# A change to a kernel

A Trainium2 kernel in Tile for eight cores. Each change is traced through the code before it is run; then its result is given, and at the end why.

## The inputs

From the reference program:

~~~python
kernel_name = 'mk_decoder_postln_d1_seqx_r8_faa8b7'
~~~

The reference program's inputs, by name, type and shape, before any split over the cores:

~~~text
x: bfloat16 [8, 256, 128]
ctx_1024: bfloat16 [8, 256, 128]
L0_attn_ln_w: bfloat16 [128]
L0_attn_ln_b: bfloat16 [128]
L0_attn_W_in: bfloat16 [128, 580]
L0_attn_dt_bias: bfloat16 [4]
L0_attn_A_log: bfloat16 [4]
L0_attn_D: bfloat16 [4]
L0_attn_rms_w: bfloat16 [256]
L0_attn_W_out: bfloat16 [256, 128]
L0_xattn_Wq: bfloat16 [128, 128]
L0_xattn_bq: bfloat16 [128]
L0_xattn_Wk: bfloat16 [128, 128]
L0_xattn_bk: bfloat16 [128]
L0_xattn_Wv: bfloat16 [128, 128]
L0_xattn_bv: bfloat16 [128]
L0_xattn_Wo: bfloat16 [128, 128]
L0_xattn_bo: bfloat16 [128]
L0_ffn_gate_kernel: bfloat16 [128, 8]
L0_ffn_w0: bfloat16 [8, 128, 512]
L0_ffn_w1: bfloat16 [8, 128, 512]
L0_ffn_wo: bfloat16 [8, 512, 128]
~~~

## The kernel

This version passes the check below.

~~~python
import numpy as np
import ml_dtypes
from concourse import bass, mybir
F32 = mybir.dt.float32
BF16 = mybir.dt.bfloat16
AF = mybir.ActivationFunctionType
ALU = mybir.AluOpType
PSUM = bass.MemoryType.PSUM
def input_shard_spec():
    return {
        "x": (("core_a", "core_b", "hbm"), None, None),
        "ctx_1024": (("core_a", "core_b", "hbm"), None, None),
    }
C_ID, C_SL, C_U, C_NG, C_HM, C_HB, C_TB, C_TC, C_END = 0, 128, 256, 384, 512, 516, 532, 788, 1044
def _consts():
    c = np.zeros((128, C_END), np.float32)
    i = np.arange(128)
    c[:, C_ID:C_ID + 128] = np.eye(128)
    c[:, C_SL:C_SL + 128] = i[:, None] > i[None, :]
    c[:, C_U:C_U + 128] = i[:, None] <= i[None, :]
    c[:, C_NG:C_NG + 128] = -30000.0 * (i[:, None] > i[None, :])
    t = np.arange(256, dtype=np.float32)
    inv = (1.0 / 10000.0 ** (np.arange(0, 16, 2, dtype=np.float32) / 16.0)).astype(np.float32)
    ang = t[None, :] * inv[:, None]
    cos = np.ones((32, 256), np.float32)
    sin = np.zeros((32, 256), np.float32)
    cos[0:16:2] = np.cos(ang)
    cos[1:16:2] = np.cos(ang)
    sin[0:16:2] = -np.sin(ang)
    sin[1:16:2] = np.sin(ang)
    c[:, C_TB:C_TB + 256] = 0.5 * np.concatenate([cos, sin, cos, sin], 0)
    c[:, C_TC:C_TC + 256] = 0.5 * np.concatenate([cos, cos, sin, sin], 0)
    for j in range(4):
        c[:, C_HM + j] = ((i // 8) % 4) == j
    c[:, C_HB:C_HB + 16] = (i[:, None] // 8) == np.arange(16)[None, :]
    return c.astype(ml_dtypes.bfloat16)
def kernel(tc, ins, outs):
    nc = tc.nc
    V, S, G, T, SP = nc.vector, nc.scalar, nc.gpsimd, nc.tensor, nc.sync
    out = outs[0]
    ctab = nc.inline_tensor(_consts(), name="ktab")
    with tc.sbuf_pool(name="sb", bufs=1) as sb:
        def st(shape, dt, name):
            return sb.tile(shape, dt, name=name)
        _ms = tc.manual_schedule()
        _ms.__enter__()
        x_sb = st([128, 2, 128], BF16, "x_sb")
        cst = st([128, C_END], BF16, "cst")
        WX = st([128, 580], BF16, "WX")
        lnw = st([128, 1], BF16, "lnw")
        lnb = st([128, 1], BF16, "lnb")
        brow = st([128, 260], BF16, "brow")
        e0 = st([128, 128], BF16, "e0")
        alog = st([128, 4], BF16, "alog")
        dsk = st([128, 4], BF16, "dsk")
        ctx = st([128, 2, 128], BF16, "ctx")
        wr = st([128, 4, 128], BF16, "wr")
        bq = st([128, 1], BF16, "bq")
        bk = st([128, 1], BF16, "bk")
        boc = st([128, 1], BF16, "boc")
        rmsw = st([128, 2], BF16, "rmsw")
        wout = st([128, 2, 128], BF16, "wout")
        gate = st([128, 8], BF16, "gate")
        w0 = st([128, 8, 512], BF16, "w0")
        w1 = st([128, 8, 512], BF16, "w1")
        wo = st([128, 8, 4, 128], BF16, "wo")
        def col(v):
            return v[:].rearrange("(p a) -> p a", a=1)
        def row(v):
            return v[:].rearrange("(a p) -> a p", a=1)
        V.memset(brow[:], 0.0)
        SP.dma_start(out=x_sb[:], in_=ins["x"][0].rearrange("(t p) d -> p t d", p=128))
        S.dma_start(out=WX[:], in_=ins["L0_attn_W_in"][:, :])
        SP.dma_start(out=cst[:, 0:C_TB], in_=ctab[:, 0:C_TB])
        S.dma_start(out=alog[:], in_=ins["L0_attn_A_log"][:].partition_broadcast(128))
        SP.dma_start(out=lnw[:], in_=col(ins["L0_attn_ln_w"]))
        S.dma_start(out=lnb[:], in_=col(ins["L0_attn_ln_b"]))
        SP.dma_start(out=brow[0:1, 0:4], in_=row(ins["L0_attn_dt_bias"]))
        SP.dma_start(out=cst[:, C_TB:], in_=ctab[:, C_TB:])
        SP.dma_start(out=dsk[:], in_=ins["L0_attn_D"][:].partition_broadcast(128))
        SP.dma_start(out=ctx[:], in_=ins["ctx_1024"][0].rearrange("(t p) d -> p t d", p=128))
        for i, nm in enumerate(("Wk", "Wv", "Wq", "Wo")):
            SP.dma_start(out=wr[:, i, :], in_=ins["L0_xattn_" + nm][:, :])
        SP.dma_start(out=wout[:], in_=ins["L0_attn_W_out"][:, :].rearrange("(c p) d -> p c d", p=128))
        SP.dma_start(out=rmsw[:], in_=ins["L0_attn_rms_w"][:].rearrange("(c p) -> p c", p=128))
        SP.dma_start(out=bk[:], in_=col(ins["L0_xattn_bk"]))
        SP.dma_start(out=brow[0:1, 4:132], in_=row(ins["L0_xattn_bv"]))
        SP.dma_start(out=bq[:], in_=col(ins["L0_xattn_bq"]))
        SP.dma_start(out=gate[:], in_=ins["L0_ffn_gate_kernel"][:, :])
        SP.dma_start(out=brow[0:1, 132:260], in_=row(ins["L0_xattn_bo"]))
        SP.dma_start(out=boc[:], in_=col(ins["L0_xattn_bo"]))
        for q in range(4):
            e2 = slice(2 * q, 2 * q + 2)
            SP.dma_start(out=w0[:, e2, :], in_=ins["L0_ffn_w0"][e2].rearrange("e d f -> d e f"))
            SP.dma_start(out=w1[:, e2, :], in_=ins["L0_ffn_w1"][e2].rearrange("e d f -> d e f"))
            SP.dma_start(out=wo[:, e2], in_=ins["L0_ffn_wo"][e2].rearrange("e (p c) d -> p e c d", p=128))
        ident = cst[:, C_ID:C_ID + 128]
        SLm = cst[:, C_SL:C_SL + 128]
        Um = cst[:, C_U:C_U + 128]
        NGm = cst[:, C_NG:C_NG + 128]
        ones = st([128, 128], BF16, "ones")
        V.memset(ones[:], 1.0)
        wz = st([128, 512], BF16, "wz")
        V.memset(wz[:], 0.0)
        nhalf = st([128, 2], F32, "nhalf")
        V.memset(nhalf[:], -0.5)
        ebase = st([128, 4], F32, "ebase")
        V.memset(ebase[:], float(np.float32(np.e)))
        V.memset(e0[:], 0.0)
        V.memset(e0[0:1, :], 1.0)
        mean1 = st([128, 128], BF16, "mean1")
        V.memset(mean1[:], 1.0 / 128)
        Vt = st([128, 2, 16, 9], BF16, "Vt")
        V.memset(Vt[:], 1.0)
        warm = st([128, 4], F32, "warm")
        S.activation(out=warm[:, 0:1], in_=nhalf[:, 0:1], func=AF.Softplus)
        def powh(dst, src):
            G.tensor_tensor(out=dst, in0=src, in1=nhalf[:, 0:dst.shape[1]], op=ALU.pow)
        bsts = {}
        def ln_a(src, eps, nm):
            bst = st([128, 6], F32, nm + "_st")
            mv = st([128, 2], F32, nm + "_mv")
            rs = st([128, 1], F32, nm + "_rs")
            V.bn_stats(out=bst[:], in_=src)
            V.bn_aggr(out=mv[:], in_=bst[:])
            V.tensor_scalar(out=rs[:], in0=mv[:, 1:2], scalar1=eps, scalar2=None, op0=ALU.add)
            powh(rs[:], rs[:])
            return mv, rs
        def norm(dst, src, mv, rs):
            V.tensor_scalar(out=dst, in0=src, scalar1=mv[:, 0:1], scalar2=rs[:], op0=ALU.subtract, op1=ALU.mult)
        OT = st([128, 2, 128], BF16, "OT")
        QT = st([128, 2, 128], BF16, "QT")
        Kx = st([128, 4, 256], BF16, "Kx")
        x1b = st([128, 2, 128], BF16, "x1b")
        y1 = st([128, 2, 128], F32, "y1")
        wT = st([128, 4, 128], BF16, "wT")
        Gc = st([128, 8], F32, "Gc")
        Gcb = st([128, 8], BF16, "Gcb")
        WG = st([128, 8], BF16, "WG")
        lgx = st([128, 2, 8], F32, "lgx")
        y1T = st([128, 2, 128], F32, "y1T")
        mv2, rs2 = [None, None], [None, None]
        isq8 = float(1.0 / np.sqrt(np.float32(8.0)))
        with tc.psum_pool(name="pP", bufs=1) as pP, tc.sbuf_pool(name="mw", bufs=4) as mw:
            pools = {}
            pAm = tc.psum_pool(name="pA", bufs=1)
            pools["a"] = pAm.__enter__()
            def ps(bank, shape, dt=F32, name="p"):
                return (pools["a"] if bank in "ABCD" else pP).tile(shape, dt, tag="bank" + bank, name=name)
            hTp = ps("A", [128, 256], BF16, "hTp")
            dtp = ps("B", [128, 2, 4], F32, "dtp")
            bcp = ps("C", [128, 2, 256], F32, "bcp")
            xp = ps("D", [128, 2, 256], F32, "xp")
            zp = ps("E", [128, 2, 256], F32, "zp")
            sg = [None, None, ps("F", [128, 4, 128], F32, "sg2")]
            def pe_warm(bank, n):
                w_ = ps(bank, [128, 512], F32, "wup")
                for _ in range(n):
                    T.matmul(w_[:], lhsT=ones[:], rhs=wz[:], start=True, stop=True)
            pe_warm("H", 8)
            bst = st([128, 2, 6], F32, "l1_st")
            mv1 = st([128, 2, 2], F32, "l1_mv")
            rs1 = st([128, 2], F32, "l1_rs")
            for t in range(2):
                V.bn_stats(out=bst[:, t, :], in_=x_sb[:, t, :])
            for t in range(2):
                V.bn_aggr(out=mv1[:, t, :], in_=bst[:, t, :])
            V.tensor_scalar(out=rs1[:], in0=mv1[:, :, 1], scalar1=1e-6, scalar2=None, op0=ALU.add)
            powh(rs1[:], rs1[:])
            aneg = st([128, 4], F32, "aneg")
            G.tensor_tensor(out=aneg[:], in0=ebase[:], in1=alog[:], op=ALU.pow)
            b_lhs = st([128, 2, 128], BF16, "b_lhs")
            for i in range(2):
                wsl = WX[:, 512 + 32 * i:544 + 32 * i]
                pr = wsl.rearrange("p (a b) -> p a b", b=2)
                if i == 0:
                    dst = b_lhs[:, 0, :].rearrange("p (r s k) -> p s r k", r=2, s=2)
                else:
                    dst = b_lhs[:, 1, :].rearrange("p (s r k) -> p s r k", r=2, s=2)
                V.tensor_copy(out=dst[:, 0], in_=wsl.unsqueeze(1).to_broadcast([128, 2, 32]))
                dsw = dst[:, 1].rearrange("p r (a b) -> p r a b", b=2)
                for b in range(2):
                    V.tensor_copy(out=dsw[:, :, :, b], in_=pr[:, :, 1 - b].unsqueeze(1).to_broadcast([128, 2, 16]))
            x2x = st([128, 2, 128], F32, "x2x")
            S.activation(out=x2x[:], in_=x_sb[:], func=AF.Copy, scale=2.0)
            xn = st([128, 2, 128], BF16, "xn")
            hT = st([128, 256], BF16, "hT")
            for t in range(2):
                V.tensor_scalar(out=xn[:, t, :], in0=x_sb[:, t, :], scalar1=mv1[:, t, 0:1], scalar2=rs1[:, t:t + 1],
                                op0=ALU.subtract, op1=ALU.mult)
                T.transpose(hTp[:, t * 128:(t + 1) * 128], xn[:, t, :], ident)
            V.tensor_scalar(out=hT[:], in0=hTp[:], scalar1=lnw[:], scalar2=lnb[:], op0=ALU.mult, op1=ALU.add)
            sg[0] = ps("A", [128, 4, 128], F32, "sg0")
            for t in range(2):
                T.matmul(dtp[:, t, :], lhsT=hT[:, t * 128:(t + 1) * 128], rhs=WX[:, 576:580], start=True, stop=False)
                T.matmul(dtp[:, t, :], lhsT=e0[:], rhs=brow[:, 0:4], start=False, stop=True)
            for i in range(2):
                T.matmul(bcp[:, i, :], lhsT=b_lhs[:, i, :], rhs=hT[:], start=True, stop=True)
            for t in range(2):
                T.matmul(xp[:, t, :], lhsT=hT[:, t * 128:(t + 1) * 128], rhs=WX[:, 256:512], start=True, stop=True)
            for c in range(2):
                T.matmul(zp[:, c, :], lhsT=WX[:, c * 128:(c + 1) * 128], rhs=hT[:], start=True, stop=True)
            dt = st([128, 2, 4], F32, "dt")
            S.activation(out=dt[:], in_=dtp[:], func=AF.Softplus)
            S.activation(out=warm[:, 1:2], in_=nhalf[:, 0:1], func=AF.Exp)
            sg[1] = ps("B", [128, 4, 128], F32, "sg1")
            ab = st([128, 2, 4], BF16, "ab")
            V.scalar_tensor_tensor(out=ab[:], in0=dt[:], scalar=-1.0, in1=aneg[:].unsqueeze(1).to_broadcast([128, 2, 4]),
                                   op0=ALU.mult, op1=ALU.mult)
            AU = st([128, 2, 4, 128], BF16, "AU")
            for t in range(2):
                V.tensor_tensor(out=AU[:, t], in0=Um.unsqueeze(1).to_broadcast([128, 4, 128]),
                                in1=ab[:, t, :].unsqueeze(2).to_broadcast([128, 4, 128]), op=ALU.mult)
            dth = st([128, 2, 4], F32, "dth")
            V.tensor_scalar(out=dth[:], in0=dt[:], scalar1=0.5, scalar2=None, op0=ALU.mult)
            idD = st([128, 4, 128], BF16, "idD")
            dskf = st([128, 4], F32, "dskf")
            G.tensor_scalar(out=dskf[:], in0=dsk[:], scalar1=0.5, scalar2=None, op0=ALU.mult)
            for h in range(4):
                G.tensor_scalar(out=idD[:, h, :], in0=ident, scalar1=dskf[:, h:h + 1], scalar2=None, op0=ALU.mult)
            woutw = st([128, 2, 128], BF16, "woutw")
            for c in range(2):
                G.tensor_scalar(out=woutw[:, c, :], in0=wout[:, c, :], scalar1=rmsw[:, c:c + 1], scalar2=16.0,
                                op0=ALU.mult, op1=ALU.mult)
            hmf = st([128, 4], F32, "hmf")
            bkm = st([128, 4], F32, "bkm")
            G.tensor_copy(out=hmf[:], in_=cst[:, C_HM:C_HM + 4])
            G.tensor_scalar(out=bkm[:], in0=hmf[:], scalar1=bk[:], scalar2=None, op0=ALU.mult)
            identf = st([128, 128], F32, "identf")
            G.tensor_copy(out=identf[:], in_=ident)
            for i in range(2):
                T.matmul(sg[i][:], lhsT=ident, rhs=NGm.unsqueeze(1).to_broadcast([128, 4, 128]), start=True, stop=False)
                T.matmul(sg[i][:], lhsT=SLm, rhs=AU[:, i], start=False, stop=True)
            tb = st([128, 2, 256], BF16, "tb")
            S.activation(out=tb[:], in_=bcp[:], func=AF.Tanh, scale=0.5)
            PBC = st([128, 2, 256], BF16, "PBC")
            V.scalar_tensor_tensor(out=PBC[:], in0=tb[:], scalar=1.0, in1=bcp[:], op0=ALU.add, op1=ALU.mult)
            V.tensor_tensor(out=PBC[:], in0=PBC[:], in1=cst[:, C_TB:C_TB + 512].rearrange("p (a b) -> p a b", a=2), op=ALU.mult)
            gp = ps("C", [128, 3, 128], F32, "gp")
            T.matmul(gp[:, 0, :], lhsT=PBC[:, 0, 0:128], rhs=PBC[:, 1, 0:128], start=True, stop=True)
            T.matmul(gp[:, 1, :], lhsT=PBC[:, 0, 128:256], rhs=PBC[:, 1, 128:256], start=True, stop=True)
            T.matmul(gp[:, 2, :], lhsT=PBC[:, 0, 0:128], rhs=PBC[:, 1, 128:256], start=True, stop=True)
            T.matmul(sg[2][:], lhsT=SLm, rhs=ab[:, 0, :].unsqueeze(2).to_broadcast([128, 4, 128]), start=True, stop=False)
            T.matmul(sg[2][:], lhsT=ones[:], rhs=AU[:, 1], start=False, stop=True)
            pe_warm("A", 2)
            tx = st([128, 2, 256], BF16, "tx")
            tz = st([128, 2, 256], BF16, "tz")
            sz = st([128, 2, 256], BF16, "sz")
            Px = st([128, 2, 256], BF16, "Px")
            Xc = st([128, 2, 256], BF16, "Xc")
            L = st([128, 3, 4, 128], BF16, "L")
            M = st([128, 3, 4, 128], BF16, "M")
            gs = st([128, 2, 128], BF16, "gs")
            S.activation(out=L[:, 0], in_=sg[0][:], func=AF.Exp)
            S.activation(out=tx[:], in_=xp[:], func=AF.Tanh, scale=0.5)
            S.activation(out=tz[:], in_=zp[:], func=AF.Tanh, scale=0.5)
            S.activation(out=L[:, 1], in_=sg[1][:], func=AF.Exp)
            def mkP(t):
                V.scalar_tensor_tensor(out=Px[:, t], in0=tx[:, t], scalar=1.0, in1=xp[:, t], op0=ALU.add, op1=ALU.mult)
                G.tensor_tensor(out=Xc[:, t].rearrange("p (h d) -> p h d", h=4), in0=Px[:, t].rearrange("p (h d) -> p h d", h=4),
                                in1=dth[:, t, :].unsqueeze(2).to_broadcast([128, 4, 64]), op=ALU.mult)
            def mkM(i):
                g_ = gp[:, 0, :] if i == 0 else gs[:, i - 1, :]
                V.tensor_tensor(out=M[:, i], in0=L[:, i], in1=g_.unsqueeze(1).to_broadcast([128, 4, 128]), op=ALU.mult)
            def mkz(t):
                s_ = slice(t * 128, t * 128 + 128)
                V.scalar_tensor_tensor(out=sz[:, :, s_], in0=tz[:, :, s_], scalar=1.0, in1=zp[:, :, s_], op0=ALU.add, op1=ALU.mult)
            mkP(0)
            mkM(0)
            S.copy(out=gs[:], in_=gp[:, 1:3, :])
            S.activation(out=L[:, 2], in_=sg[2][:], func=AF.Exp)
            mkz(0)
            mkP(1)
            wTp = ps("G", [128, 4, 128], BF16, "wTp")
            for i in range(4):
                T.transpose(wTp[:, i, :], wr[:, i, :], ident)
            S.copy(out=wT[:], in_=wTp[:])
            yz = st([128, 2, 2, 128], BF16, "yz")
            sq = st([128, 2, 2, 128], BF16, "sq")
            x1T = st([128, 2, 128], BF16, "x1T")
            yp, op_, ss_, rr = [None] * 2, [None] * 2, [None] * 2, [None] * 2
            def ystage(lt):
                yp[lt] = ps("AF"[lt], [128, 2, 128], F32, f"yp{lt}")
                for h in range(4):
                    dst = yp[lt][64 * (h % 2):64 * (h % 2) + 64, h // 2, :]
                    hs = slice(h * 64, h * 64 + 64)
                    T.matmul(dst, lhsT=Px[:, lt, hs], rhs=idD[:, h, :], start=True, stop=False)
                    if lt == 0:
                        T.matmul(dst, lhsT=Xc[:, 0, hs], rhs=M[:, 0, h, :], start=False, stop=True)
                    else:
                        T.matmul(dst, lhsT=Xc[:, 1, hs], rhs=M[:, 1, h, :], start=False, stop=False)
                        T.matmul(dst, lhsT=Xc[:, 0, hs], rhs=M[:, 2, h, :], start=False, stop=True)
            def yzstage(lt):
                V.tensor_tensor(out=yz[:, lt], in0=sz[:, :, lt * 128:(lt + 1) * 128], in1=yp[lt][:], op=ALU.mult)
                V.tensor_tensor(out=sq[:, lt], in0=yz[:, lt], in1=yz[:, lt], op=ALU.mult)
                ss_[lt] = ps("CA"[lt], [128, 1], F32, f"ss{lt}")
                op_[lt] = ps("BG"[lt], [128, 128], F32, f"op{lt}")
                for c in range(2):
                    T.matmul(ss_[lt][:], lhsT=sq[:, lt, c, :], rhs=ones[:, 0:1], start=(c == 0), stop=(c == 1))
                for c in range(2):
                    T.matmul(op_[lt][:, 0:128], lhsT=yz[:, lt, c, :], rhs=woutw[:, c, :], start=(c == 0), stop=(c == 1))
            def rms(lt):
                rr[lt] = st([128, 1], F32, f"rr{lt}")
                V.tensor_scalar(out=rr[lt][:], in0=ss_[lt][:], scalar1=4e-6 * 256, scalar2=None, op0=ALU.add)
                powh(rr[lt][:], rr[lt][:])
            def y1stage(lt):
                V.scalar_tensor_tensor(out=y1[:, lt, :], in0=op_[lt][:, 0:128], scalar=rr[lt][:], in1=x2x[:, lt, :],
                                       op0=ALU.mult, op1=ALU.add)
            def ln2(lt):
                mv2[lt], rs2[lt] = ln_a(y1[:, lt, :], 1e-5, f"l2{lt}")
            def x1norm(lt):
                norm(x1b[:, lt, :], y1[:, lt, :], mv2[lt], rs2[lt])
            def x1stage(lt):
                x1Tp = ps("AF"[lt], [128, 128], BF16, f"x1Tp{lt}")
                T.transpose(x1Tp[:], x1b[:, lt, :], ident)
                V.tensor_copy(out=x1T[:, lt], in_=x1Tp[:])
            def qstage(lt):
                qp = ps("BG"[lt], [128, 128], F32, f"qp{lt}")
                T.matmul(qp[:], lhsT=wT[:, 2, :], rhs=x1T[:, lt], start=True, stop=True)
                V.tensor_scalar(out=QT[:, lt], in0=qp[:], scalar1=bq[:], scalar2=None, op0=ALU.add)
            ystage(0)
            cTp = ps("H", [128, 256], BF16, "cTp")
            cT = st([128, 256], BF16, "cT")
            for t in range(2):
                T.transpose(cTp[:, t * 128:(t + 1) * 128], ctx[:, t, :], ident)
            S.copy(out=cT[:], in_=cTp[:])
            yzstage(0)
            mkM(1)
            rms(0)
            mkM(2)
            ystage(1)
            mkz(1)
            kp = ps("C", [128, 256], F32, "kp")
            T.matmul(kp[:], lhsT=wT[:, 0, :], rhs=cT[:], start=True, stop=True)
            vp = ps("D", [128, 2, 128], F32, "vp")
            for t in range(2):
                T.matmul(vp[:, t, :], lhsT=cT[:, t * 128:(t + 1) * 128], rhs=wT[:, 1, :], start=True, stop=False)
                T.matmul(vp[:, t, :], lhsT=e0[:], rhs=brow[:, 4:132], start=False, stop=True)
            for j in range(4):
                S.activation(out=Kx[:, j, :], in_=kp[:], func=AF.Identity, scale=hmf[:, j:j + 1], bias=bkm[:, j:j + 1])
            S.copy(out=Vt[:, :, :, 0:8], in_=vp[:].rearrange("p t (h d) -> p t h d", d=8))
            def router_xa(t):
                y1Tp = ps("H", [128, 128], F32, f"y1Tp{t}")
                T.transpose(y1Tp[:], y1[:, t, :], identf[:])
                V.tensor_copy(out=y1T[:, t, :], in_=y1Tp[:])
            def router_xb(t):
                lgp = ps("H", [128, 8], F32, f"lgp{t}")
                T.matmul(lgp[:], lhsT=y1T[:, t, :], rhs=Gc[:], start=True, stop=True)
                V.tensor_scalar(out=lgx[:, t, :], in0=lgp[:], scalar1=rs2[t][:], scalar2=None, op0=ALU.mult)
            y1stage(0)
            ln2(0)
            gm = ps("H", [128, 32], F32, "gm")
            T.matmul(gm[:, 0:8], lhsT=mean1[:], rhs=gate[:], start=True, stop=True)
            pe_warm("E", 2)
            yzstage(1)
            pe_warm("E", 2)
            x1norm(0)
            rms(1)
            x1stage(0)
            pe_warm("E", 1)
            y1stage(1)
            qstage(0)
            pe_warm("E", 1)
            V.tensor_tensor(out=Gc[:], in0=gate[:], in1=gm[:, 0:8], op=ALU.subtract)
            V.tensor_copy(out=Gcb[:], in_=Gc[:])
            ln2(1)
            pAm.__exit__(None, None, None)
            res = st([128, 2, 128], BF16, "res")
            gcount = [0]
            def pg(shape, dt=F32, name="g"):
                gcount[0] += 1
                return ps("GH"[gcount[0] % 2], shape, dt, name)
            xT = st([128, 2, 128], BF16, "xT")
            xe = st([128, 2, 8, 128], BF16, "xe")
            sps, pts, os_ = {}, {}, {}
            def s_unit(u):
                pS = pools["s"]
                t, jj, gg = u // 4, (u // 2) % 2, u % 2
                sps[u] = pS.tile([128, 2, 512], F32, tag="s", bufs=2, name="sp")
                sv = sps[u][:].rearrange("p g (j k q) -> p g j k q", j=2, k=2)
                for ji in range(2):
                    for kt in range(2):
                        for gi in range(2):
                            g, j = 2 * gg + gi, 2 * jj + ji
                            T.matmul(sv[:, gi, ji, kt, :], lhsT=Kx[32 * g:32 * g + 32, j, kt * 128:(kt + 1) * 128],
                                     rhs=QT[32 * g:32 * g + 32, t, :], start=True, stop=True)
            def e_unit(u):
                pts[u] = mw.tile([128, 2, 2, 2, 128], BF16, tag="pt", name="pt")
                S.activation(out=pts[u][:].rearrange("p g j k q -> p g (j k q)"), in_=sps[u][:], func=AF.Exp, scale=isq8)
            def o_unit(u):
                t, jj, gg = u // 4, (u // 2) % 2, u % 2
                if u == 0:
                    oboth = ps("E", [128, 2, 16, 9], F32, "os")
                    os_[0], os_[1] = oboth[:, 0], oboth[:, 1]
                for gi in range(2):
                    for ji in range(2):
                        h = 4 * (2 * gg + gi) + 2 * jj + ji
                        for kt in range(2):
                            T.matmul(os_[t][:, h, :], lhsT=pts[u][:, gi, ji, kt, :], rhs=Vt[:, kt, h, :],
                                     start=(kt == 0), stop=(kt == 1))
            R = {}
            def r0(t):
                rec = st([128, 16], F32, f"rec{t}")
                on = st([128, 16, 8], BF16, f"on{t}")
                V.reciprocal(out=rec[:], in_=os_[t][:, :, 8])
                V.tensor_tensor(out=on[:], in0=os_[t][:, :, 0:8], in1=rec[:].unsqueeze(2).to_broadcast([128, 16, 8]), op=ALU.mult)
                R[t, "on"] = on
            def r0b(t):
                on = R[t, "on"]
                oTp = pg([128, 128], BF16, "oTp")
                T.transpose(oTp[:], on[:].rearrange("p h d -> p (h d)"), ident)
                V.tensor_copy(out=OT[:, t, :], in_=oTp[:])
            def r1(t):
                ap_ = R[t, "ap"] = pg([128, 136], F32, "ap")
                T.matmul(ap_[:, 0:128], lhsT=ident, rhs=x1b[:, t, :], start=True, stop=False)
                T.matmul(ap_[:, 0:128], lhsT=e0[:], rhs=brow[:, 132:260], start=False, stop=False)
                T.matmul(ap_[:, 0:128], lhsT=OT[:, t, :], rhs=wT[:, 3, :], start=False, stop=True)
                T.matmul(ap_[:, 128:136], lhsT=boc[:].to_broadcast([128, 128]), rhs=Gcb[:], start=True, stop=False)
                T.matmul(ap_[:, 128:136], lhsT=OT[:, t, :], rhs=WG[:], start=False, stop=True)
            def r2(t):
                ap_ = R[t, "ap"]
                R[t, "ln"] = ln_a(ap_[:, 0:128], 1e-5, f"l3{t}")
                lgs = R[t, "lgs"] = st([128, 8], F32, f"lgs{t}")
                V.tensor_tensor(out=lgs[:], in0=lgx[:, t, :], in1=ap_[:, 128:136], op=ALU.add)
                m8 = st([128, 8], F32, f"m8{t}")
                V.max(out=m8[:], in_=lgs[:])
                nb = R[t, "nb"] = st([128, 1], F32, f"nb{t}")
                V.tensor_scalar(out=nb[:], in0=m8[:, 0:1], scalar1=m8[:, 1:2], scalar2=0.5, op0=ALU.add, op1=ALU.mult)
                mk = R[t, "mk"] = st([128, 8], F32, f"mk{t}")
                V.tensor_scalar(out=mk[:], in0=lgs[:], scalar1=m8[:, 1:2], scalar2=0.5, op0=ALU.is_ge, op1=ALU.mult)
            def r3(t):
                mv3, rs3 = R[t, "ln"]
                d8 = R[t, "d8"] = st([128, 8], F32, f"d8{t}")
                V.tensor_scalar(out=d8[:], in0=R[t, "lgs"][:], scalar1=R[t, "nb"][:], scalar2=rs3[:], op0=ALU.subtract, op1=ALU.mult)
                x2b = R[t, "x2b"] = st([128, 128], BF16, f"x2b{t}")
                norm(x2b[:], R[t, "ap"][:, 0:128], mv3, rs3)
                xTp = pg([128, 128], BF16, "xTp")
                T.transpose(xTp[:], x2b[:], ident)
                V.tensor_copy(out=xT[:, t, :], in_=xTp[:])
            def r3t(t):
                tg = R[t, "tg"] = st([128, 8], F32, f"tg{t}")
                S.activation(out=tg[:], in_=R[t, "d8"][:], func=AF.Tanh)
            def r4(t):
                cb = R[t, "cb"] = st([128, 8], BF16, f"cb{t}")
                V.scalar_tensor_tensor(out=cb[:], in0=R[t, "tg"][:], scalar=1.0, in1=R[t, "mk"][:], op0=ALU.add, op1=ALU.mult)
            def r5(t, hf):
                cbp = pg([128, 4, 128], F32, "cbp")
                for e in range(4):
                    T.matmul(cbp[:, e, :], lhsT=R[t, "cb"][:, 4 * hf + e:4 * hf + e + 1].to_broadcast([128, 128]), rhs=ident,
                             start=True, stop=True)
                R[t, "cbp", hf] = cbp
            def r6(t, hf):
                V.tensor_tensor(out=xe[:, t, 4 * hf:4 * hf + 4, :], in0=xT[:, t, :].unsqueeze(1).to_broadcast([128, 4, 128]),
                                in1=R[t, "cbp", hf][:], op=ALU.mult)
            def acc_start(t):
                R[t, "acc"] = ps("FE"[t], [128, 128], F32, f"moe{t}")
                T.matmul(R[t, "acc"][:], lhsT=ident, rhs=R[t, "x2b"][:], start=True, stop=False)
            H = {}
            done = [0, 0]
            OFF = (4, 6, 9, 11, 13)
            def m_h1(u):
                t, e = u // 8, u % 8
                H[u, 1] = pools["h"].tile([128, 512], F32, tag="h", bufs=4, name="h1")
                for c in range(4):
                    T.matmul(H[u, 1][:, c * 128:(c + 1) * 128], lhsT=w0[:, e, c::4], rhs=xT[:, t, :], start=True, stop=True)
            def m_h2(u):
                t, e = u // 8, u % 8
                H[u, 2] = pools["h"].tile([128, 512], F32, tag="h", bufs=4, name="h2")
                for c in range(4):
                    T.matmul(H[u, 2][:, c * 128:(c + 1) * 128], lhsT=w1[:, e, c::4], rhs=xe[:, t, e, :], start=True, stop=True)
            def m_silu(u):
                sl = H[u, "sl"] = mw.tile([128, 512], BF16, tag="sl", name="sl")
                S.activation(out=sl[:], in_=H[u, 1][:], func=AF.Silu)
            def m_mul(u):
                it = H[u, "it"] = mw.tile([128, 512], BF16, tag="it", name="it")
                if u in OFF:
                    h2s = mw.tile([128, 512], BF16, tag="h2s", bufs=2, name="h2s")
                    S.copy(out=h2s[:], in_=H[u, 2][:])
                    G.tensor_tensor(out=it[:], in0=H[u, "sl"][:], in1=h2s[:], op=ALU.mult)
                else:
                    V.tensor_tensor(out=it[:], in0=H[u, "sl"][:], in1=H[u, 2][:], op=ALU.mult)
            def m_wo(u):
                t, e = u // 8, u % 8
                for c in range(4):
                    T.matmul(R[t, "acc"][:], lhsT=H[u, "it"][:, c * 128:(c + 1) * 128], rhs=wo[:, e, c, :],
                             start=False, stop=(done[t] == 7 and c == 3))
                done[t] += 1
            def fin_a(t):
                R[t, "ln4"] = ln_a(R[t, "acc"][:], 1e-5, f"l4{t}")
            def fin_b(t):
                norm(res[:, t, :], R[t, "acc"][:], *R[t, "ln4"])
            pSm = tc.psum_pool(name="pS", bufs=1, reuse_waits="tile")
            pools["s"] = pSm.__enter__()
            s_unit(0)
            s_unit(1)
            e_unit(0)
            T.matmul(gm[:, 8:16], lhsT=wr[:, 3, :], rhs=Gcb[:], start=True, stop=True)
            V.tensor_copy(out=WG[:], in_=gm[:, 8:16])
            router_xa(0)
            x1norm(1)
            x1stage(1)
            router_xb(0)
            qstage(1)
            for u in range(8):
                if u:
                    e_unit(u)
                if u == 4:
                    r0b(0)
                if u == 5:
                    r1(0)
                    r2(0)
                if u + 2 < 8:
                    s_unit(u + 2)
                o_unit(u)
                if u == 0:
                    router_xa(1)
                if u == 1:
                    router_xb(1)
                if u == 3:
                    r0(0)
                if u == 6:
                    r3(0)
                pe_warm("F", 1)
            r3t(0)
            pSm.__exit__(None, None, None)
            pHm = tc.psum_pool(name="pH", bufs=1, reuse_waits="tile")
            pools["h"] = pHm.__enter__()
            S.activation(out=warm[:, 2:3], in_=nhalf[:, 0:1], func=AF.Silu)
            r0(1)
            r4(0)
            m_h1(0)
            m_h1(1)
            r5(0, 0)
            r5(0, 1)
            r6(0, 0)
            r0b(1)
            m_h2(0)
            acc_start(0)
            r6(0, 1)
            r1(1)
            side = {0: lambda: r2(1), 1: lambda: (r3(1), r3t(1)), 2: lambda: (r4(1), r5(1, 0), r5(1, 1)),
                    3: lambda: r6(1, 0), 4: lambda: r6(1, 1), 5: lambda: acc_start(1)}
            pend = []
            for u in range(16):
                if u + 1 < 16:
                    m_h2(u + 1)
                if u + 2 < 16:
                    m_h1(u + 2)
                m_silu(u)
                m_mul(u)
                pend.append((u + (3 if u in OFF else 1), u))
                for due, v in sorted(pend):
                    if due <= u:
                        m_wo(v)
                        pend.remove((due, v))
                        if v // 8 == 0 and done[0] == 8:
                            fin_a(0)
                            side[u + 1] = lambda: fin_b(0)
                if u in side:
                    side[u]()
            for due, v in sorted(pend):
                m_wo(v)
            fin_a(1)
            fin_b(1)
            pHm.__exit__(None, None, None)
        every = [st([128, 8, 128], BF16, f"every{t}") for t in range(2)]
        _ms.__exit__(None, None, None)
        with tc.collective(replica_groups=[list(range(8))], shared_outs=[every[0][:], every[1][:]], sems=2) as cc:
            incs = []
            for t in range(2):
                incs.append(cc.remote_dma_broadcast_einops(every[t][:], res[:, t, :], remote_sem=cc.sems[t],
                                                           repeat="R p d -> S p R d"))
            for t in range(2):
                cc.wait_inc(cc.sems[t], incs[t], acquire=[every[t][:]])
        for t in range(2):
            nc.sync.dma_start(out=out[:, t * 128:(t + 1) * 128, :].rearrange("r p d -> p r d"), in_=every[t][:])
~~~

## The check

Each version is built for the chip and then run in the instruction-level simulator with its race detector on. The run must end, and the outputs must be finite and agree with the reference within bounds. A version can fail by a data race, a semaphore race, a deadlock, NaN or inf, wrong values, a read of memory that it has not written, or a refusal by the build. The simulator fills memory that was never written with NaN and refuses most reads of bytes that still belong to an earlier tile. Tile gives a tile its slot at its first write; tiles of one tag take their slots in the order in which the code first writes them, while other ready work may be reordered; a deadlock over slots is found when the kernel is built. The race detector takes semaphore waits and drains, with what follows from them, as order. Queue order serves between TensorE's matmuls and transposes, except in the row-tile case below; on another engine it does not order a compute instruction's write after an earlier compute instruction's read, whatever the distance. It also counts as data races, when nothing orders them, two engines on one PSUM bank and 32-partition quadrant, reads included; two matmuls from different row tiles of one tiling mode into one bank and quadrant; and two Pool instructions in which different Q7 cores both read or both write the same 16 partitions, the cores being counted from each operand's start partition. A wait on an engine's compute instruction covers its earlier compute instructions. Most reads of SBUF or PSUM bytes last written under another tensor's name are refused, padding included.

## Change 1, to the kernel above

~~~diff
--- before.py
+++ after.py
@@ -110,8 +110,12 @@
         V.memset(e0[0:1, :], 1.0)
         mean1 = st([128, 128], BF16, "mean1")
         V.memset(mean1[:], 1.0 / 128)
-        Vt = st([128, 2, 16, 9], BF16, "Vt")
-        V.memset(Vt[:], 1.0)
+        Vx = st([128, 2, 4, 4, 32], BF16, "Vx")
+        Ox = st([128, 4, 32], BF16, "Ox")
+        G.memset(Vx[:], 0.0)
+        G.memset(Ox[:], 0.0)
+        for j in range(4):
+            G.memset(Ox[:, j, 8 * j:8 * j + 8], 1.0)
         warm = st([128, 4], F32, "warm")
         S.activation(out=warm[:, 0:1], in_=nhalf[:, 0:1], func=AF.Softplus)
         def powh(dst, src):
@@ -338,7 +342,10 @@
                 T.matmul(vp[:, t, :], lhsT=e0[:], rhs=brow[:, 4:132], start=False, stop=True)
             for j in range(4):
                 S.activation(out=Kx[:, j, :], in_=kp[:], func=AF.Identity, scale=hmf[:, j:j + 1], bias=bkm[:, j:j + 1])
-            S.copy(out=Vt[:, :, :, 0:8], in_=vp[:].rearrange("p t (h d) -> p t h d", d=8))
+            for j in range(4):
+                for t in range(2):
+                    S.copy(out=Vx[:, t, :, j, 8 * j:8 * j + 8],
+                           in_=vp[:, t, :].rearrange("p (g j d) -> p g j d", g=4, j=4)[:, :, j, :])
             def router_xa(t):
                 y1Tp = ps("H", [128, 128], F32, f"y1Tp{t}")
                 T.transpose(y1Tp[:], y1[:, t, :], identf[:])
@@ -353,7 +360,7 @@
             T.matmul(gm[:, 0:8], lhsT=mean1[:], rhs=gate[:], start=True, stop=True)
             pe_warm("E", 2)
             yzstage(1)
-            pe_warm("E", 2)
+            pe_warm("E", 3)
             x1norm(0)
             rms(1)
             x1stage(0)
@@ -374,42 +381,34 @@
             xe = st([128, 2, 8, 128], BF16, "xe")
             sps, pts, os_ = {}, {}, {}
             def s_unit(u):
-                pS = pools["s"]
-                t, jj, gg = u // 4, (u // 2) % 2, u % 2
-                sps[u] = pS.tile([128, 2, 512], F32, tag="s", bufs=2, name="sp")
-                sv = sps[u][:].rearrange("p g (j k q) -> p g j k q", j=2, k=2)
-                for ji in range(2):
-                    for kt in range(2):
-                        for gi in range(2):
-                            g, j = 2 * gg + gi, 2 * jj + ji
-                            T.matmul(sv[:, gi, ji, kt, :], lhsT=Kx[32 * g:32 * g + 32, j, kt * 128:(kt + 1) * 128],
-                                     rhs=QT[32 * g:32 * g + 32, t, :], start=True, stop=True)
+                t, j = u // 4, u % 4
+                sps[u] = pools["s"].tile([128, 4, 2, 128], F32, tag="s", bufs=2, name="sp")
+                for kt in range(2):
+                    for g in (0, 2, 1, 3):
+                        T.matmul(sps[u][:, g, kt, :], lhsT=Kx[32 * g:32 * g + 32, j, kt * 128:(kt + 1) * 128],
+                                 rhs=QT[32 * g:32 * g + 32, t, :], start=True, stop=True)
             def e_unit(u):
-                pts[u] = mw.tile([128, 2, 2, 2, 128], BF16, tag="pt", name="pt")
-                S.activation(out=pts[u][:].rearrange("p g j k q -> p g (j k q)"), in_=sps[u][:], func=AF.Exp, scale=isq8)
+                pts[u] = mw.tile([128, 4, 2, 128], BF16, tag="pt", name="pt")
+                S.activation(out=pts[u][:], in_=sps[u][:], func=AF.Exp, scale=isq8)
+            nd = {}
             def o_unit(u):
-                t, jj, gg = u // 4, (u // 2) % 2, u % 2
+                t, j = u // 4, u % 4
                 if u == 0:
-                    oboth = ps("E", [128, 2, 16, 9], F32, "os")
-                    os_[0], os_[1] = oboth[:, 0], oboth[:, 1]
-                for gi in range(2):
-                    for ji in range(2):
-                        h = 4 * (2 * gg + gi) + 2 * jj + ji
-                        for kt in range(2):
-                            T.matmul(os_[t][:, h, :], lhsT=pts[u][:, gi, ji, kt, :], rhs=Vt[:, kt, h, :],
-                                     start=(kt == 0), stop=(kt == 1))
+                    nd["n"] = ps("E", [128, 2, 128], F32, "num")
+                    nd["d"] = ps("F", [128, 2, 128], F32, "den")
+                for kt in range(2):
+                    fl = dict(start=(j == 0 and kt == 0), stop=(j == 3 and kt == 1))
+                    for g in range(4):
+                        T.matmul(nd["n"][32 * g:32 * g + 32, t, :], lhsT=Vx[:, kt, g, j, :], rhs=pts[u][:, g, kt, :],
+                                 tile_position=(0, 32 * g), **fl)
+                    for g in range(4):
+                        T.matmul(nd["d"][32 * g:32 * g + 32, t, :], lhsT=Ox[:, j, :], rhs=pts[u][:, g, kt, :],
+                                 tile_position=(0, 32 * g), **fl)
             R = {}
             def r0(t):
-                rec = st([128, 16], F32, f"rec{t}")
-                on = st([128, 16, 8], BF16, f"on{t}")
-                V.reciprocal(out=rec[:], in_=os_[t][:, :, 8])
-                V.tensor_tensor(out=on[:], in0=os_[t][:, :, 0:8], in1=rec[:].unsqueeze(2).to_broadcast([128, 16, 8]), op=ALU.mult)
-                R[t, "on"] = on
-            def r0b(t):
-                on = R[t, "on"]
-                oTp = pg([128, 128], BF16, "oTp")
-                T.transpose(oTp[:], on[:].rearrange("p h d -> p (h d)"), ident)
-                V.tensor_copy(out=OT[:, t, :], in_=oTp[:])
+                rec = st([128, 128], F32, f"rec{t}")
+                V.reciprocal(out=rec[:], in_=nd["d"][:, t, :])
+                V.tensor_tensor(out=OT[:, t, :], in0=rec[:], in1=nd["n"][:, t, :], op=ALU.mult)
             def r1(t):
                 ap_ = R[t, "ap"] = pg([128, 136], F32, "ap")
                 T.matmul(ap_[:, 0:128], lhsT=ident, rhs=x1b[:, t, :], start=True, stop=False)
@@ -453,7 +452,7 @@
                 V.tensor_tensor(out=xe[:, t, 4 * hf:4 * hf + 4, :], in0=xT[:, t, :].unsqueeze(1).to_broadcast([128, 4, 128]),
                                 in1=R[t, "cbp", hf][:], op=ALU.mult)
             def acc_start(t):
-                R[t, "acc"] = ps("FE"[t], [128, 128], F32, f"moe{t}")
+                R[t, "acc"] = ps("EF"[t], [128, 128], F32, f"moe{t}")
                 T.matmul(R[t, "acc"][:], lhsT=ident, rhs=R[t, "x2b"][:], start=True, stop=False)
             H = {}
             done = [0, 0]
@@ -493,34 +492,30 @@
             pools["s"] = pSm.__enter__()
             s_unit(0)
             s_unit(1)
-            e_unit(0)
             T.matmul(gm[:, 8:16], lhsT=wr[:, 3, :], rhs=Gcb[:], start=True, stop=True)
             V.tensor_copy(out=WG[:], in_=gm[:, 8:16])
             router_xa(0)
-            x1norm(1)
-            x1stage(1)
-            router_xb(0)
-            qstage(1)
             for u in range(8):
-                if u:
-                    e_unit(u)
-                if u == 4:
-                    r0b(0)
+                e_unit(u)
+                if u + 2 < 8:
+                    s_unit(u + 2)
                 if u == 5:
                     r1(0)
                     r2(0)
-                if u + 2 < 8:
-                    s_unit(u + 2)
                 o_unit(u)
                 if u == 0:
+                    x1norm(1)
+                    x1stage(1)
+                if u == 1:
+                    router_xb(0)
+                    qstage(1)
                     router_xa(1)
-                if u == 1:
+                if u == 2:
                     router_xb(1)
                 if u == 3:
                     r0(0)
                 if u == 6:
                     r3(0)
-                pe_warm("F", 1)
             r3t(0)
             pSm.__exit__(None, None, None)
             pHm = tc.psum_pool(name="pH", bufs=1, reuse_waits="tile")
@@ -533,11 +528,10 @@
             r5(0, 0)
             r5(0, 1)
             r6(0, 0)
-            r0b(1)
             m_h2(0)
+            r1(1)
+            r6(0, 1)
             acc_start(0)
-            r6(0, 1)
-            r1(1)
             side = {0: lambda: r2(1), 1: lambda: (r3(1), r3t(1)), 2: lambda: (r4(1), r5(1, 0), r5(1, 1)),
                     3: lambda: r6(1, 0), 4: lambda: r6(1, 1), 5: lambda: acc_start(1)}
             pend = []
~~~

### Trace

**Step 1. Hunks in the diff's order.**
1. `Vt` is replaced by `Vx` [128,2,4,4,32] and `Ox` [128,4,32], both BF16 and filled by `G.memset`.
2. One `S.copy` of `vp` into `Vt` becomes eight copies into `Vx`.
3. One `pe_warm("E", 2)` becomes 3.
4. `s_unit` takes j = u % 4 and writes a [128,4,2,128] F32 tile, tag "s", bufs=2. `e_unit` follows the new shape. `o_unit` writes `num` (bankE) and `den` (bankF) with column tiles. `r0` writes `OT` directly and `r0b` goes.
5. `acc_start` uses "EF"[t] instead of "FE"[t].
6. The main loop: `e_unit(0)` moves inside, and `x1norm(1)`, `x1stage(1)`, `router_xb(0)`, `qstage(1)` move from before the loop to after `o_unit(0)` and `o_unit(1)`. `router_xa(1)` and `router_xb(1)` move one trip later, and `pe_warm("F", 1)` goes.
7. `r0b(1)` goes; `r1(1)` and `acc_start(0)` are reordered.

**Step 2. Constants.** Does each byte of `Vx` and `Ox` have a writer? `G.memset(Vx[:], 0.0)` and `G.memset(Ox[:], 0.0)` cover all; four more memsets set `Ox[:, j, 8j:8j+8]` to 1. All start at partition 0 over 128 partitions, so each Q7 core writes its own 16 partitions throughout. GpSimd touches SBUF only. The later ScalarE copies into `Vx` overlap the memset, and Tile records that dependency. Nothing is wrong here.

**Step 3. The V copies.** For j=0, t=0 the output `Vx[:, 0, :, 0, 0:8]` is [128,4,8]; the input `vp[:, 0, :]` viewed as (g j d) at j=0 is [128,4,8]. For j=3 the output is columns 24:32 and the input is channels 32g+24..32g+31. Head h = 4g+j agrees with the mask `((i // 8) % 4) == j` and with `Kx[32 * g:32 * g + 32, j, ...]`. The values are right.

**Step 4. Arithmetic of `o_unit`.** For g, output partition 32g+8j+d receives head 4g+j, which is channel 8h+d. Other columns of `Vx[:, kt, g, j, :]` are zero, so accumulation over j adds nothing false. `Ox[:, j, :]` spreads the key sum over partitions 8j..8j+8 of each quadrant. `OT[:, t, :]` is then channel by query, as `r1` needs. Flags: start only at j=0, kt=0, one per quadrant and t. At u=4 the start clears bits for t=0's columns, but that group has ended at u=3 and its data stays. Sound. All of these matmuls have row tile 0 with K=128, and `num` and `den` lie in separate banks. `r0` has at most one PSUM input per Vector instruction: `rec` is SBUF, `nd["n"]` is PSUM.

**Step 5. Banks of the score tile.** `sps[u]` is 4·2·128·4 = 4096 bytes per partition, two banks. `sps[u][:, g, kt, :]` starts at byte 1024g + 512kt. So g=0 and g=1 are in the first bank, g=2 and g=3 in the second. Which row tile writes each? `lhsT=Kx[32 * g:32 * g + 32, ...]` puts the matmul on row tile 32g. In trip kt=0 the order is g = 0, 2, 1, 3: row tile 0 writes the first bank, row tile 64 the second, row tile 32 the first, row tile 96 the second. Then kt=1 repeats it.

All four outputs cover 128 partitions, so row tiles 0 and 32 write one bank on the same quadrants. No wait stands between them, since both are TensorE instructions of one unit and have only queue order. The Trainium skill's PSUM page says that different row tiles may not access one bank at the same time and that software must see to it. Placing g=2 between them is spacing, not order. The old tile [128,2,512] had `gi` as its bank index, one row tile per bank. This is a data race, if the run gets that far.

**Step 6. Bank E and F lifetimes.** `ps` gives bankF from `pP`, bufs=1. Its writers in order: `sg2`, `yp1`, then in the new loop? At u=0 the code reads `o_unit(u)` followed by `x1norm(1)` and `x1stage(1)`. `o_unit(0)` first writes `den`, `nd["d"] = ps("F", ...)`. `x1stage(1)` asks `x1Tp = ps("AF"[lt], ...)` with lt=1, so it is also bankF.

When does `den` release its slot? After its last accessor, `V.reciprocal(out=rec[:], in_=nd["d"][:, t, :])` in `r0(1)`, which comes after the loop. That read needs `o_unit(4)` to `o_unit(7)`, since t=1 columns are written there. Those need `e_unit(4)`, which needs `s_unit(4)` with `rhs=QT[32 * g:32 * g + 32, 1, :]`. `QT[:, 1]` is written by `qstage(1)` from `x1T[:, 1]`, which is copied from `x1Tp` in `x1stage(1)`.

So `x1Tp1` waits for `den`'s release, and `den`'s release waits for `x1Tp1`. Could the allocation be taken in the other order? Tiles of one tag are first written in code order, and `den` is written at the `o_unit(0)` line before `x1stage(1)`. Before the change `x1stage(1)` ran ahead of the loop, and the loop's bankF tiles were short warm-up tiles. The cycle closes.

**Step 7. The rest of the tags.** bankE: `num` follows the warm-ups; `moe0` takes it after `r0(1)`, issued before `acc_start(0)`. `moe1` takes F after `den`. The `pg` sequence with `oTp` gone: `ap0` H, `xTp0` G, `cbp` H, `cbp` G, `ap1` H. `ap1` waits for `r6(0,0)`, which comes before it. `xTp1` G waits for `r6(0,1)`, which also precedes it. bankH: `y1Tp0`, `lgp0`, `y1Tp1`, `lgp1` each have their readers before the next first write. These do not block.

**Step 8. Weighing.** Two faults stand. The row-tile conflict of step 5 would be a data race in the simulator. The cycle over bankF of step 6 holds on every schedule and is met when the kernel is built, ahead of any simulated instruction. The forecast is a deadlock over the one bankF slot, between `den` and `x1Tp1`.

Verdict before the run: it deadlocks (chance of passing: 2 in 100).

### Result

The version deadlocked.

~~~text
concourse.bass_interp.DeadlockException: Deadlock detected!
Tile x1Tp1_492 (needed by I-493, InstMatmult from kernel.py::319) is waiting for a slot of tag 'bankF' of pool 'pP' (bufs=1); all of that tag's slots are held by den_474.
If the tiles on a line above must be live at the same time, raise bufs= for their tag or give some of them another tag.
Core 0, ins I-494, InstTensorCopy from kernel.py::320 deadlocked waiting for instruction I-493, InstMatmult from kernel.py::319 to complete in instruction I-494
Core 0, ins I-498, InstMatmult from kernel.py::388 deadlocked waiting for instruction I-493, InstMatmult from kernel.py::319 to start in instruction I-498
Core 0, ins I-499, InstMatmult from kernel.py::388 deadlocked waiting for instruction I-498, InstMatmult from kernel.py::388 to start in instruction I-499
Core 0, ins I-500, InstMatmult from kernel.py::388 deadlocked waiting for instruction I-499, InstMatmult from kernel.py::388 to start in instruction I-500
Core 0, ins I-502, InstMatmult from kernel.py::388 deadlocked waiting for instruction I-501, InstMatmult from kernels/tile
~~~

## Trying a fix

Step 6 found this fault: `x1Tp1_492`, needed by I-493 at line 319, the transpose in `x1stage(1)`, cannot get 'bankF' (bufs=1), held by `den_474`; the later lines wait on it and the last is cut. `x1Tp1` moves to bankG, free between `op1` and `qp1`; step 5's bank sharing is mended too.

~~~diff
--- before.py
+++ after.py
@@ -316,5 +316,5 @@
                 norm(x1b[:, lt, :], y1[:, lt, :], mv2[lt], rs2[lt])
             def x1stage(lt):
-                x1Tp = ps("AF"[lt], [128, 128], BF16, f"x1Tp{lt}")
+                x1Tp = ps("AG"[lt], [128, 128], BF16, f"x1Tp{lt}")
                 T.transpose(x1Tp[:], x1b[:, lt, :], ident)
                 V.tensor_copy(out=x1T[:, lt], in_=x1Tp[:])
@@ -382,27 +382,34 @@
             sps, pts, os_ = {}, {}, {}
             def s_unit(u):
-                t, j = u // 4, u % 4
-                sps[u] = pools["s"].tile([128, 4, 2, 128], F32, tag="s", bufs=2, name="sp")
-                for kt in range(2):
-                    for g in (0, 2, 1, 3):
-                        T.matmul(sps[u][:, g, kt, :], lhsT=Kx[32 * g:32 * g + 32, j, kt * 128:(kt + 1) * 128],
-                                 rhs=QT[32 * g:32 * g + 32, t, :], start=True, stop=True)
+                t, jj, gg = u // 4, (u // 2) % 2, u % 2
+                sps[u] = pools["s"].tile([128, 2, 2, 2, 128], F32, tag="s", bufs=2, name="sp")
+                for ji in range(2):
+                    for kt in range(2):
+                        for gi in range(2):
+                            g, j = 2 * gg + gi, 2 * jj + ji
+                            T.matmul(sps[u][:, gi, ji, kt, :], lhsT=Kx[32 * g:32 * g + 32, j, kt * 128:(kt + 1) * 128],
+                                     rhs=QT[32 * g:32 * g + 32, t, :], start=True, stop=True)
             def e_unit(u):
-                pts[u] = mw.tile([128, 4, 2, 128], BF16, tag="pt", name="pt")
-                S.activation(out=pts[u][:], in_=sps[u][:], func=AF.Exp, scale=isq8)
+                pts[u] = mw.tile([128, 2, 2, 2, 128], BF16, tag="pt", name="pt")
+                S.activation(out=pts[u][:].rearrange("p g j k q -> p g (j k q)"),
+                             in_=sps[u][:].rearrange("p g j k q -> p g (j k q)"), func=AF.Exp, scale=isq8)
             nd = {}
             def o_unit(u):
-                t, j = u // 4, u % 4
+                t, jj, gg = u // 4, (u // 2) % 2, u % 2
                 if u == 0:
                     nd["n"] = ps("E", [128, 2, 128], F32, "num")
                     nd["d"] = ps("F", [128, 2, 128], F32, "den")
-                for kt in range(2):
-                    fl = dict(start=(j == 0 and kt == 0), stop=(j == 3 and kt == 1))
-                    for g in range(4):
-                        T.matmul(nd["n"][32 * g:32 * g + 32, t, :], lhsT=Vx[:, kt, g, j, :], rhs=pts[u][:, g, kt, :],
-                                 tile_position=(0, 32 * g), **fl)
-                    for g in range(4):
-                        T.matmul(nd["d"][32 * g:32 * g + 32, t, :], lhsT=Ox[:, j, :], rhs=pts[u][:, g, kt, :],
-                                 tile_position=(0, 32 * g), **fl)
+                for ji in range(2):
+                    j = 2 * jj + ji
+                    for kt in range(2):
+                        fl = dict(start=(j == 0 and kt == 0), stop=(j == 3 and kt == 1))
+                        for gi in range(2):
+                            g = 2 * gg + gi
+                            T.matmul(nd["n"][32 * g:32 * g + 32, t, :], lhsT=Vx[:, kt, g, j, :],
+                                     rhs=pts[u][:, gi, ji, kt, :], tile_position=(0, 32 * g), **fl)
+                        for gi in range(2):
+                            g = 2 * gg + gi
+                            T.matmul(nd["d"][32 * g:32 * g + 32, t, :], lhsT=Ox[:, j, :],
+                                     rhs=pts[u][:, gi, ji, kt, :], tile_position=(0, 32 * g), **fl)
             R = {}
             def r0(t):
~~~

`x1Tp1` now waits for `op1`, read before it, and `qp1` follows the copy out of it, so `den` no longer closes a cycle. Each score unit gives each of its two banks one row tile; slot reuse waits for the exponential. Each quadrant still starts at j=0 and stops at j=3, and t=0 ends before t=1 starts. The remaining risk is the untested run of the column-tile sums and their flags. Chance of passing: 84 in 100.

The patched version passed the check.

The pass confirms that the slots can be ordered and that the detector finds no race in the regrouped scores and column-tile sums; the patched version was not run on a chip. It cures the cycle. The layout change gives up the unit of one `j` with all four `g`; the column-tile sums stay. No run tested either hunk alone. Calling `x1norm(1)` and then `x1stage(1)` before `o_unit(0)` looks like another place to mend the cycle; no run tried it, and `x1stage(1)` alone would read `x1b[:, 1, :]` before its write.

## Why change 1 failed

The deciding rule is the one stated under the check: a tile gets its slot at its first write, and tiles of one tag are first written in code order. Before the change `x1stage(1)` ran ahead of the loop, and the loop's bankF tiles were warm-ups that nobody read. That order, and a bankF without a long-lived accumulator in that loop, protected these lines.

On a chip. The build stops while the instructions are being ordered, so no program exists and nothing reaches a chip.

The trace in hindsight. Step 6 decided it, and the build stopped on the pair that it names. Recounted: step 5's 4096-byte tile and its 1024g + 512kt offsets hold, and step 7's `pg` order H, G, H, G, H, G holds. Step 5's second fault, row tiles 0 and 32 in one bank, was not reached by the failing run. The patched version does not have it: in `[128, 2, 2, 2, 128]` the `gi` stride is 2048 bytes, so each bank of a unit has one row tile. The runs settle the slot order; none of them showed that race.

To carry over. When a PSUM accumulator that lives across a loop takes over a single-buffered tag, list every later first write on that tag and check that the accumulator's last use does not depend on any of them, through data or through an engine order that the build keeps.
